# A change to a kernel

A Trainium2 kernel in Tile. Each change is traced through the code before it is run; then its result is given, and at the end why.

## The reference

~~~python
import numpy as np
import jax
import jax.numpy as jnp
def _softmax(x, axis=-1):
    return jax.nn.softmax(x, axis=axis)
def _gelu(x):
    return jax.nn.gelu(x, approximate=True)
def _silu(x):
    return jax.nn.silu(x)
def _sigmoid(x):
    return jax.nn.sigmoid(x)
def _layernorm(x, axis=-1, eps=1e-5):
    m = jnp.mean(x, axis=axis, keepdims=True)
    v = jnp.var(x, axis=axis, keepdims=True)
    return (x - m) / jnp.sqrt(v + eps)
def _scatter_add(tgt, idx, src, axis=0):
    return tgt.at[idx].add(src)
def _segment_sum(src, seg, n):
    return jax.ops.segment_sum(src, seg, n)
kernel_name = 'mk_conv_preact_d2_conv_nchw256_f8a961'
def setup_inputs(seed: int = 0):
    np.random.seed(seed)
    _w = jnp.asarray
    def _rec_inputs():
        import jax
        import jax.numpy as jnp
        _gk = jax.random.key(seed)
        x = -0.0002928 + 1 * jax.random.normal(jax.random.fold_in(_gk, 1), (4, 256, 64, 64), jnp.float32)
        return x
    x = _rec_inputs()
    def _L0_conv_setup():
        import jax, jax.numpy as jnp
        import numpy as np
        from jax import lax
        NUM_HEADS = 8
        HEAD_DIM = 32
        DIM = NUM_HEADS * HEAD_DIM
        SR = 2
        B, H, W = (4, 64, 64)
        key = jax.random.key(seed)
        ks = jax.random.split(key, 6)
        x = jax.random.normal(ks[0], (B, DIM, H, W), dtype=jnp.float32)
        Wq = jax.random.normal(ks[1], (DIM, DIM), dtype=jnp.float32) * (1.0 / np.sqrt(DIM))
        Wk = jax.random.normal(ks[2], (DIM, DIM, SR, SR), dtype=jnp.float32) * (1.0 / np.sqrt(DIM * SR * SR))
        Wv = jax.random.normal(ks[3], (DIM, DIM, SR, SR), dtype=jnp.float32) * (1.0 / np.sqrt(DIM * SR * SR))
        rel_h = jax.random.normal(ks[4], (1, NUM_HEADS, HEAD_DIM, 1, H // SR), dtype=jnp.float32)
        rel_w = jax.random.normal(ks[5], (1, NUM_HEADS, HEAD_DIM, W // SR, 1), dtype=jnp.float32)
        return {'x': x, 'Wq': Wq, 'Wk': Wk, 'Wv': Wv, 'rel_h': rel_h, 'rel_w': rel_w}
    _L0_conv_all = _L0_conv_setup()
    _L0_conv_in = {k: v for k, v in _L0_conv_all.items() if k in ('Wq', 'Wk', 'Wv', 'rel_h', 'rel_w', )}
    del _L0_conv_all
    def _L1_conv_setup():
        import jax, jax.numpy as jnp
        import numpy as np
        from jax import lax
        DIM = 256
        NUM_HEADS = 8
        AREA = 4
        HEAD_DIM = DIM // NUM_HEADS
        def _conv1x1(x, w, b):
            return jnp.einsum('bchw,oc->bohw', x, w) + b[None, :, None, None]
        def _dwconv7(x, w, b):
            y = lax.conv_general_dilated(x, w, window_strides=(1, 1), padding=[(3, 3), (3, 3)], dimension_numbers=('NCHW', 'OIHW', 'NCHW'), feature_group_count=x.shape[1])
            return y + b[None, :, None, None]
        key = jax.random.key(seed)
        ks = jax.random.split(key, 7)
        B, C, H, W = (4, DIM, 64, 64)
        x = jax.random.normal(ks[0], (B, C, H, W), dtype=jnp.float32)
        s = 0.02
        w_qkv = jax.random.normal(ks[1], (3 * C, C), dtype=jnp.float32) * s
        b_qkv = jnp.zeros((3 * C,), dtype=jnp.float32)
        w_pe = jax.random.normal(ks[2], (C, 1, 7, 7), dtype=jnp.float32) * s
        b_pe = jnp.zeros((C,), dtype=jnp.float32)
        w_proj = jax.random.normal(ks[3], (C, C), dtype=jnp.float32) * s
        b_proj = jnp.zeros((C,), dtype=jnp.float32)
        return {'x': x, 'w_qkv': w_qkv, 'b_qkv': b_qkv, 'w_pe': w_pe, 'b_pe': b_pe, 'w_proj': w_proj, 'b_proj': b_proj}
    _L1_conv_all = _L1_conv_setup()
    _L1_conv_in = {k: v for k, v in _L1_conv_all.items() if k in ('w_qkv', 'b_qkv', 'w_pe', 'b_pe', 'w_proj', 'b_proj', )}
    del _L1_conv_all
    return {
        "x": x,
        "L0_conv_Wq": _L0_conv_in["Wq"],
        "L0_conv_Wk": _L0_conv_in["Wk"],
        "L0_conv_Wv": _L0_conv_in["Wv"],
        "L0_conv_rel_h": _L0_conv_in["rel_h"],
        "L0_conv_rel_w": _L0_conv_in["rel_w"],
        "L1_conv_w_qkv": _L1_conv_in["w_qkv"],
        "L1_conv_b_qkv": _L1_conv_in["b_qkv"],
        "L1_conv_w_pe": _L1_conv_in["w_pe"],
        "L1_conv_b_pe": _L1_conv_in["b_pe"],
        "L1_conv_w_proj": _L1_conv_in["w_proj"],
        "L1_conv_b_proj": _L1_conv_in["b_proj"],
    }
def reference(x, L0_conv_Wq, L0_conv_Wk, L0_conv_Wv, L0_conv_rel_h, L0_conv_rel_w, L1_conv_w_qkv, L1_conv_b_qkv, L1_conv_w_pe, L1_conv_b_pe, L1_conv_w_proj, L1_conv_b_proj):
    import jax
    import jax.numpy as jnp
    def _L0_conv_ref(x, Wq, Wk, Wv, rel_h, rel_w):
        import jax, jax.numpy as jnp
        import numpy as np
        from jax import lax
        NUM_HEADS = 8
        HEAD_DIM = 32
        DIM = NUM_HEADS * HEAD_DIM
        SR = 2
        B, H, W = (4, 64, 64)
        b, c, h, w = x.shape
        nh, hd = (NUM_HEADS, HEAD_DIM)
        scale = hd ** (-0.5)
        dn = ('NCHW', 'OIHW', 'NCHW')
        q = jnp.einsum('oc,bchw->bohw', Wq, x).reshape(b, nh, hd, h * w)
        k = lax.conv_general_dilated(x, Wk, window_strides=(SR, SR), padding='VALID', dimension_numbers=dn).reshape(b, nh, hd, -1)
        v = lax.conv_general_dilated(x, Wv, window_strides=(SR, SR), padding='VALID', dimension_numbers=dn).reshape(b, nh, hd, -1)
        attn = jnp.einsum('bhdn,bhdm->bhnm', q, k)
        pos = (rel_h + rel_w).reshape(nh, hd, -1)
        attn = attn + jnp.einsum('bhdn,hdm->bhnm', q, pos)
        attn = jax.nn.softmax(attn * scale, axis=-1)
        out = jnp.einsum('bhdm,bhnm->bhdn', v, attn).reshape(b, c, h, w)
        return out
    def _L1_conv_ref(x, w_qkv, b_qkv, w_pe, b_pe, w_proj, b_proj):
        import jax, jax.numpy as jnp
        import numpy as np
        from jax import lax
        DIM = 256
        NUM_HEADS = 8
        AREA = 4
        HEAD_DIM = DIM // NUM_HEADS
        def _conv1x1(x, w, b):
            return jnp.einsum('bchw,oc->bohw', x, w) + b[None, :, None, None]
        def _dwconv7(x, w, b):
            y = lax.conv_general_dilated(x, w, window_strides=(1, 1), padding=[(3, 3), (3, 3)], dimension_numbers=('NCHW', 'OIHW', 'NCHW'), feature_group_count=x.shape[1])
            return y + b[None, :, None, None]
        B, C, H, W = x.shape
        N = H * W
        nh, hd, area = (NUM_HEADS, HEAD_DIM, AREA)
        Na = N // area
        Ba = B * area
        qkv = _conv1x1(x, w_qkv, b_qkv)
        qkv = qkv.reshape(B, 3 * C, N).transpose(0, 2, 1)
        qkv = qkv.reshape(Ba, Na, nh, 3, hd)
        q = qkv[:, :, :, 0, :]
        k = qkv[:, :, :, 1, :]
        v = qkv[:, :, :, 2, :]
        scale = jnp.asarray(hd, x.dtype) ** (-0.5)
        attn = jnp.einsum('bihd,bjhd->bhij', q, k) * scale
        attn = jax.nn.softmax(attn, axis=-1)
        out = jnp.einsum('bhij,bjhd->bihd', attn, v)
        out = out.reshape(B, N, C)
        v_full = v.reshape(B, N, C)
        out = out.reshape(B, H, W, C).transpose(0, 3, 1, 2)
        v_full = v_full.reshape(B, H, W, C).transpose(0, 3, 1, 2)
        out = out + _dwconv7(v_full, w_pe, b_pe)
        return _conv1x1(out, w_proj, b_proj)
    def _gn(v, G=32, eps=1e-5):
        B_, C_, H_, W_ = v.shape
        g = v.reshape(B_, G, C_ // G, H_, W_)
        m = jnp.mean(g, axis=(2, 3, 4), keepdims=True)
        s = jnp.var(g, axis=(2, 3, 4), keepdims=True)
        return ((g - m) / jnp.sqrt(s + eps)).reshape(v.shape)
    def _ln_c(v, eps=1e-6):
        m = jnp.mean(v, axis=1, keepdims=True)
        s = jnp.var(v, axis=1, keepdims=True)
        return (v - m) / jnp.sqrt(s + eps)
    def _ln_t(v, eps=1e-5):
        m = jnp.mean(v, axis=-1, keepdims=True)
        s = jnp.var(v, axis=-1, keepdims=True)
        return (v - m) / jnp.sqrt(s + eps)
    def _to_tokens(v):
        B_, C_, H_, W_ = v.shape
        return v.reshape(B_, C_, H_ * W_).transpose(0, 2, 1)
    def _from_tokens(t, like):
        B_, C_, H_, W_ = like.shape
        return t.transpose(0, 2, 1).reshape(B_, C_, H_, W_)
    x = x + _L0_conv_ref(_gn(x), L0_conv_Wq, L0_conv_Wk, L0_conv_Wv, L0_conv_rel_h, L0_conv_rel_w)
    x = x + _L1_conv_ref(_gn(x), L1_conv_w_qkv, L1_conv_b_qkv, L1_conv_w_pe, L1_conv_b_pe, L1_conv_w_proj, L1_conv_b_proj)
    return x
~~~

## The kernel

This version passes the check below. Parts that the changes do not touch are left out, as marked.

~~~python
from collections import deque
from contextlib import ExitStack
import concourse.bass as bass
import concourse.tile as tile
from concourse import mybir
from concourse.masks import make_identity
from concourse._compat import with_exitstack
FP = mybir.dt.float32
I32 = mybir.dt.int32
AF = mybir.ActivationFunctionType
ALU = mybir.AluOpType
AX = mybir.AxisListType
P = 128
B, C, HH, WW = 4, 256, 64, 64
N = HH * WW
# ... lines 16 to 18 left out
TA = N // NAREA
RA = HH // NAREA
MK = 1024
NKT = MK // P
CH = 512
NCH = N // CH
# ... lines 25 to 30 left out
TY, TX, NY, XT, NP, TC = 16, 2, 4, WW // 2 + 4, 88, 8
# ... lines 32 to 38 left out
BLOCKS = [("A", b) for b in range(B)] + [("B", b) for b in range(B)]
UNITS = 2 * NCH
PHASES = -(-2 * len(BLOCKS) * UNITS * NKT // 3)
# ... lines 42 to 59 left out
):
# ... lines 61 to 129 left out
    turn = [0]
    def ps_pair(name):
        turn[0] += 1
        return ps_banks(turn[0] % 3, name)
    def ps_side(name):
        if now[0] < 0:
            return ps_pair(name)[:, 0, :]
        return psum.tile([P, CH], FP, tag="side", name=name, bufs=1)
    plan = {}
    def at(g, j, f):
        g, j = g + int(j // NKT), int(j % NKT)
# ... lines 141 to 151 stand in the diff
        next(side[0][1], None)
        if side[0][0] == 0:
# ... lines 154 to 163 stand in the diff
        else:
            quick.append(f)
    stats, norms = {}, {}
    def stats_of(key):
        if key not in stats:
            stats[key] = pool.tile([P, CT, NCH, 6], FP, tag="st", name=f"st_{key[0]}{key[1]}", bufs=2)
        return stats[key]
    def plan_norm(key, g, j):
        name = f"{key[0]}{key[1]}"
        made = {}
        def aggregate():
# ... lines 175 to 178 left out
            for t in range(CT):
                V.bn_aggr(out=mv[:, t, :], in_=stats[key][:, t].rearrange("p c s -> p (c s)"))
# ... lines 181 to 188 left out
        def variances():
# ... lines 190 to 192 left out
            norm = pool.tile([P, 2, CT], FP, tag="norm", name=f"norm_{name}", bufs=8)
            shift, rstd = norm[:, 0, :], norm[:, 1, :]
# ... lines 195 to 197 left out
            norms[key] = shift, rstd
# ... lines 199 to 201 left out
    def normalize(key, dst, src, t, by_vector=False):
        while key not in norms:
            while begun():
                advance()
            quick.popleft()()
        shift, rstd = norms[key]
# ... lines 208 to 213 left out
    def k_tile(key):
        return pool.tile([P, 2, MK], FP, tag="k", name="k_" + "_".join(map(str, key)), bufs=2)
    def v_tile(key):
        return pool.tile([P, NKT, C], FP, tag="v", name="v_" + "_".join(map(str, key)), bufs=2)
# ... lines 218 to 231 left out
    def score_product(out, s, h, cols):
        g, j = divmod(s, NKT)
        rows, unit = slice(HD * h, HD * h + HD), units[g]
# ... lines 235 to 237 left out
    def scores(f):
# ... lines 239 to 246 left out
        if half is not None:
# ... lines 248 to 254 left out
        if half is not None:
# ... lines 256 to 259 left out
        def exp_full(n):
            g, j = divmod(full, NKT)
# ... lines 262 to 267 left out
        def exp_half():
            if half is None:
                return
            (g, j), u = divmod(half[0], NKT), half[1]
# ... lines 272 to 278 left out
    def weighted(s, av, u=None):
        g, j = divmod(s, NKT)
        unit, v = units[g], units[g][3]()
        for h in range(4):
            if u is None:
# ... lines 284 to 287 left out
            T.matmul(
                out, lhsT=v[:, j, unit[0] * P + HD * h : unit[0] * P + HD * h + HD], rhs=rhs,
                start=(j == 0 and not u), stop=(j == NKT - 1), skip_group_check=True,
            )
    def add_up(s, n):
        g = s // NKT
# ... lines 294 to 296 left out
    def divisors(g, *extra):
        dens[g] = ps_side("den") if g < len(units) - 1 else ps_pair("den")[:, 0, :]
        acc = accs.pop(g)
        sets = [lambda h: acc[:, 2 * (h % 2) + h // 2, :]] + [lambda h: made_p[s, h % 2][:, h // 2, :] for s in extra]
        for n, p in enumerate(sets):
# ... lines 302 to 306 left out
    def divide(g, unit):
        if g == len(units) - 1:
            rb = pool.tile([P, CH], FP, tag="p", name="rb", bufs=PB)
            V.reciprocal(rb, dens[g])
            V.tensor_mul(unit[4]()[:, unit[0], :], avs.pop(g), rb)
            spare.extend((dens.pop(g), rb))
# ... lines 313 to 316 left out
        S.copy(den_sb, dens.pop(g))
        G.dma_start(rows, den_sb[0:P:HD, :])
        G.dma_start(few[:, 0, :], rows.rearrange("h (q n) -> (h q) n", n=CH // HD))
        made = {}
        def reciprocals():
            rb = made["rb"] = pool.tile([P, CH], FP, tag="rb", name="rb", bufs=1)
            recs = dram.tile([4, CH], FP, tag="recs", name=f"recs_{g}", bufs=4)
            V.reciprocal(few[:, 1, :], few[:, 0, :])
            V.tensor_reduce(sums[:, :, g], few, AX.X, ALU.add)
            G.dma_start(recs.rearrange("h (q n) -> (h q) n", n=CH // HD), few[:, 1, :])
            for h in range(4):
                G.dma_start(rb[HD * h : HD * h + HD, :], recs[h : h + 1, :].to_broadcast([HD, CH]))
# ... lines 329 to 335 stand in the diff
        return atts[key]
    def plan_a(b, u, prep):
        key = ("A", b)
        early = prep - (5 if b else 0)
        areas = {}
        seen = {}
        def look(c):
            seen[c] = first[c] if b == 0 else load_chunk(b, c, "xs")
        def add_stats(c):
            for t in range(CT):
                V.bn_stats(out=stats_of(key)[:, t, c, :], in_=seen[c][:, t, :])
        taps = {}
        def load(a):
            areas[a] = [first[2 * a + half] if b == 0 else load_chunk(b, 2 * a + half, "xa") for half in range(2)]
        def make_taps(a, n):
            t, i, half = n // 4, n // 2 % 2, n % 2
            if n == 0:
                h = pool.tile([P, CT, TA], FP, tag="h", name=f"taps_{b}_{a}", bufs=3)
                taps[a] = h.rearrange("p t (u w n) -> p t u w n", u=2, w=2)
            normalize(
                key,
                taps[a][:, t, i, :, P * half : P * half + P].rearrange("p w (i j) -> p w i j", j=32),
                areas[a][half].rearrange("p t (i u j w) -> p t u w i j", u=2, w=2, j=32)[:, t, i], t,
                b == 0 and a == 0 and half == 1,
            )
            if n == 7:
                areas.pop(a)
# ... lines 363 to 368 stand in the diff
                product(
                    ps, lhsT=wk0_sb[:, t, 2 * i + w, qd * P : (qd + 1) * P], rhs=taps[a][:, t, i, w],
                    start=(n == 0), stop=(n == 7),
                )
                if n % 2 and n < 7:
                    yield
            S.copy(k[:, qd, a * 256 : (a + 1) * 256], ps)
            if a == NAREA - 1:
                rows = k[:, qd, :].rearrange("p (i j) -> p i j", j=32)
                V.tensor_add(rows, rows, relh_sb[:, qd : qd + 1, :].to_broadcast([P, 32, 32]))
                V.tensor_add(rows, rows, relw_sb[:, qd, :].unsqueeze(2).to_broadcast([P, 32, 32]))
                if qd == 1:
                    ks[key] = k
# ... lines 382 to 387 stand in the diff
                product(
                    ps, lhsT=taps[a][:, t, i, w, m * P : (m + 1) * P], rhs=wv0_sb[:, t, 2 * i + w, :],
                    start=(n == 0), stop=(n == 7),
                )
                if n % 2 and n < 7:
                    yield
            S.copy(v[:, 2 * a + m, :], ps)
            if a == NAREA - 1 and m == 1:
                vs[key] = v
        for c in range(NCH):
            at(early + c // 2, 4 * (c % 2), lambda c=c: look(c))
            at(early + c // 2, 4 * (c % 2) + 3, lambda c=c: add_stats(c))
        plan_norm(key, early + 4 if b != 1 else 0, 1)
        for a in range(NAREA):
# ... lines 402 to 408 stand in the diff
        xcs, hqs, made_q = {}, {}, {}
        def fetch(c):
            hqs[c] = load_chunk(b, c, "hq")
# ... lines 412 to 417 stand in the diff
            for t in range(CT):
                product(
                    ps, lhsT=wq0_sb[:, t, qd * P : (qd + 1) * P], rhs=hq[:, t, :], start=(t == 0), stop=(t == CT - 1)
                )
                if t == 0:
                    yield
            S.copy(made_q[c][:, qd, :], ps)
            if qd == 1:
                qs["A", b, c] = made_q.pop(c)
                hqs.pop(c)
        def load_residual(c):
            xcs[c] = load_chunk(b, c, "xc")
        def add_residual(c):
            V.tensor_add(xcs[c], xcs[c], atts["A", b, c])
        def store_chunk(c):
            xc = xcs.pop(c)
            for t in range(CT):
                V.bn_stats(out=stats_of(("B", b))[:, t, c, :], in_=xc[:, t, :])
            nc.sync.dma_start(xmid[b][c], xc)
        for c in range(NCH):
# ... lines 438 to 444 stand in the diff
            at(g + 4, 2, lambda c=c: store_chunk(c))
        return [
            (
                n % 2,
                lambda n=n: need(qs, ("A", b, n // 2))[:, n % 2, :],
                lambda: need(ks, key),
                lambda: need(vs, key),
                lambda n=n: att_of(("A", b, n // 2)),
            )
            for n in range(UNITS)
        ]
    def plan_b(b, u):
        key = ("B", b)
        hs = {}
        def load(a):
            hs[a] = pool.tile([P, CT, TA], FP, tag="h", name=f"h1_{b}_{a}", bufs=3)
            for half in range(2):
                nc.sync.dma_start(hs[a][:, :, half * CH : (half + 1) * CH], xmid[b][2 * a + half])
        def norm(a, t):
# ... lines 464 to 469 stand in the diff
            for t in range(CT):
                product(
                    ps, lhsT=wqkv_sb[:, t, 1, qd * P : (qd + 1) * P],
                    rhs=hs[a][:, t, half * CH : (half + 1) * CH], start=(t == 0), stop=(t == CT - 1),
                )
                if t == 0:
                    yield
            S.activation(
                k[:, qd, :].rearrange("p (r f t x) -> p t r f x", r=4, f=TX, t=4)[:, 2 * half : 2 * half + 2],
                ps.rearrange("p (t r x f) -> p t r f x", t=2, r=4, f=TX), AF.Identity, bias=bqkv_sb[:, 1, qd : qd + 1],
            )
            if qd == 1 and half == 1:
                ks["B", b, a] = k
        def load_v(a, n):
            vcs[a, n] = pool.tile([P, 2, 4 * TX, XT], FP, tag="vc", name=f"vc_{b}_{a}_{n}", bufs=4)
            nc.sync.dma_start(vcs[a, n], vala[b][a][:, :, 2 * n : 2 * n + 2].rearrange("t c h f x -> (t c) h f x"))
        def make_v(a, n):
            if n == 0:
                kvs["v"] = v_tile(("B", b, a))
            v, vc = kvs["v"], vcs.pop((a, n))
            V.transpose(
                out=v[:, :, 2 * n * HD : 2 * (n + 1) * HD].rearrange("p j (h x) -> p h j x", h=2),
                in_=vc[:, :, :, 1 : 1 + WW // TX],
            )
# ... lines 494 to 499 stand in the diff
            for t in range(CT):
                product(
                    ps, lhsT=wqkv_sb[:, t, 0, qd * P : (qd + 1) * P],
                    rhs=hs[c // 2][:, t, (c % 2) * CH : (c % 2 + 1) * CH],
                    start=(t == 0), stop=(t == CT - 1),
                )
                if t == 0:
                    yield
            S.activation(q[:, qd, :], ps, AF.Identity, bias=bqkv_sb[:, 0, qd : qd + 1])
            if qd == 1:
                qs["B", b, c] = q
        for a in range(NAREA):
# ... lines 512 to 518 stand in the diff
                at(g - 3, 1 + 2 * n, lambda a=a, n=n: load_v(a, n))
                at(g - 2, 1 + 2 * n, lambda a=a, n=n: make_v(a, n))
        for c in range(NCH):
            at(u + 2 * c - 2, 4, lambda c=c: soon_tasks([(2, make_q, c, qd) for qd in range(2)]))
        rest, made_x = {}, {}
        def load_residual(c):
            made_x[c] = chunk_tile(f"xm_{b}_{c}")
            nc.sync.dma_start(made_x[c], xmid[b][c])
        def load_rest(c, t):
            if t == 0:
                rest[c] = chunk_tile(f"cv_{b}_{c}")
            cv = rest[c]
            for y in range(c * RC, (c + 1) * RC):
                n, r = y // TY, TY - 1 - y % TY
                nc.sync.dma_start(
                    cv[:, t, :].rearrange("p (f r x) -> p r f x", f=TX, r=RC)[:, y - c * RC],
                    conv[b][t * P : (t + 1) * P, r * TX : (r + 1) * TX, n, :],
                )
        def by_column(a):
            return a.rearrange("p (f q) -> p q f", f=TX)
        def add_conv(c, ts=range(CT)):
            cv, att = rest[c], atts["B", b, c]
            for t in ts:
                V.scalar_tensor_tensor(
# ... lines 543 to 545 left out
        def project(c, to):
# ... lines 547 to 556 left out
            if to == 1:
                rest.pop(c)
                nc.sync.dma_start(ov[b][:, :, c * CH : (c + 1) * CH], made_x.pop(c))
        def project_last(c):
            cv, xm, ps = rest[c], made_x[c], [ps_pair("ops")[:, 0, :] for _ in range(CT)]
            for t in range(CT):
                if t == CT - 1:
                    divide(len(units) - 1, units[-1])
                    add_conv(c, [t])
                    for n in range(2):
                        V.tensor_reduce(sums[:, n, len(units) - 1 :], spare[n], AX.X, ALU.add)
# ... lines 568 to 572 left out
            within = pool.tile([P, 2 * len(units)], FP, tag="p", name="within", bufs=PB)
# ... lines 574 to 598 left out
        return [
            (
                n % 2,
                lambda n=n: need(qs, ("B", b, n // 2))[:, n % 2, :],
                lambda n=n: need(ks, ("B", b, n // 4)),
                lambda n=n: need(vs, ("B", b, n // 4)),
# ... lines 605 to 608 left out
    def plan_zeros(g):
# ... lines 610 to 621 left out
        def taps():
# ... lines 623 to 630 left out
        def matrices(k, dcs):
            if k not in made:
                made[k] = pool.tile([NP, 2, TY, TX * TC], FP, tag="band", name=f"made_{k}", bufs=2)
            band = made[k]
            for dc in dcs:
                p = NP // 2 * (dc // 2 % 2) + dc % 2
                nc.sync.dma_start(
                    band[p : p + 2 * (TY + 6) - 1 : 2, dc // 4],
                    bass.AP(
                        tensor=bands.tensor, offset=bands.offset + (k * BY * BX + TX + 5 - dc) * TC,
                        ap=[[BX * TC, TY + 6], [BX * TC, TY], [1, TX * TC]],
                    ),
                )
            if TX + 5 in dcs:
                nc.sync.dma_start(mats[k], made.pop(k))
        at(g, 0, zeros)
        at(g, 4, taps)
# ... lines 648 to 654 stand in the diff
            made["h"] = chunk_tile(f"hv_{b}_{c}")
            nc.sync.dma_start(made["h"], xmid[b][c])
        def norm(t):
# ... lines 658 to 665 stand in the diff
                product(
                    ps, lhsT=wqkv_sb[:, tt, 2, t * P : (t + 1) * P], rhs=h[:, tt, :],
                    start=(tt == 0), stop=(tt == CT - 1),
                )
                if tt == 0:
                    yield
            S.activation(
                vout[:, :, :, 1 : 1 + WW // TX], ps.rearrange("p (r x f) -> p r f x", r=RC, f=TX), AF.Identity,
                bias=bqkv_sb[:, 2, t : t + 1],
            )
            for n in range(2):
                nc.sync.dma_start(
                    vala[b][c // 2][2 * (c % 2) + n, :, 4 * t : 4 * t + 4].rearrange("c h f x -> h c (f x)"),
                    vout[:, 4 * n : 4 * n + 4].rearrange("p r f x -> p (r f x)"),
                )
            out = vout.rearrange("p r f x -> p r (f x)")
            for f in range(TX):
                at_row = (1 - f) * (XT - 1)
                nc.sync.dma_start(
                    vals[b][HALO + c * RC : HALO + (c + 1) * RC, f, t * P : (t + 1) * P, :].rearrange("r p x -> p r x"),
                    out[:, :, at_row : at_row + XT],
                )
            if t == CT - 1:
                stored[b, c] = True
# ... lines 690 to 698 stand in the diff
        if not shares:
            return
        b, k = shares[0]
        for c in range(NCH):
            if must:
                need(stored, (b, c))
            elif (b, c) not in stored:
                return
        shares.popleft()
        row, size = C * XT, TC * XT
        if b and (b * (C // TC) + k) % 3 == 2:
            place = const.tile([P, 2 * CT * 4 * C], FP, tag="wkv", name=f"share_{b}_{k}")
            n = 2 * NY * size
            xs = place[:NP, :n].rearrange("p (h y c x) -> p h y c x", h=2, y=NY, c=TC)
            band = place[:NP, n : n + 2 * TY * TX * TC].rearrange("p (h y m) -> p h y m", h=2, y=TY)
# ... lines 714 to 720 stand in the diff
            nc.sync.dma_start(
                xs[p : p + NP // 2, a // 2].rearrange("p y c x -> p y (c x)")[:, :, : size - 3],
                bass.AP(
                    tensor=vals[b].tensor, offset=vals[b].offset + k * size + a,
                    ap=[[row, NP // 2], [TY * TX * row, NY], [1, size - 3]],
                ),
            )
    def convolve(b, n):
# ... lines 729 to 735 stand in the diff
                        T.matmul(
                            ps[HD * m : HD * m + HD, (2 * k + i) * size : (2 * k + i + 1) * size].rearrange(
                                "p (y x) -> p y x", y=NY
                            ),
                            lhsT=band[:, half].rearrange("p y (x c) -> p (y x) c", c=TC)[:, :, 4 * i + m],
                            rhs=xs[:, half, :, 4 * i + m, : WW // TX], start=(half == 0), stop=(half == 1),
                        )
            if k == 0:
                load_share(False)
                yield
        out = pool.tile([P, 4, size], FP, tag="cout", name=f"cout_{b}_{n}", bufs=2)
        S.copy(out.rearrange("p i y -> p (i y)"), ps)
        nc.sync.dma_start(
            conv[b][16 * n : 16 * n + 16].rearrange("(i c) m y x -> (c m) i (y x)", i=4), out
        )
        load_share(False)
        yield
    def plan_conv(b, n, start):
        when = int(start * NKT)
# ... lines 755 to 761 stand in the diff
        if layer == "A":
            units += plan_a(b, u, u - UNITS)
            plan_norm(("B", b), u + UNITS + 2, 3)
        else:
            units += plan_b(b, u)
    plan_zeros(2)
    for b in range(B):
        for c in range(NCH):
            plan_values(b, c, (18.4, 46, 55, 80)[b] + (1.7, 0.8, 1.2, 1.6)[b] * c)
        for n in range(C // 16):
            plan_conv(b, n, (33, 54.5, 67.5, 96.5)[b] + (0.85, 0.75, 0.95, 0.95)[b] * n)
    def do(g, j):
        for f in plan.pop((g, j), []):
            f()
    for g, j in sorted(k for k in plan if k[0] < 0):
        do(g, j)
        while side:
            advance()
    engines = mybir.EngineType
    ctx.enter_context(
        tc.manual_schedule(engines={engines.PE, engines.Activation, engines.DVE, engines.Pool, engines.SP})
    )
    final = len(units) - 1
    av_of, weights_left, sums_left, opened = {}, {}, {}, set()
    to_add, to_divide = deque(), deque()
    def accumulate(s, u):
        g = s // NKT
        if g not in weights_left:
            av_of[g] = psum.tile([P, CH], FP, tag="av", name="av", bufs=1)
            weights_left[g] = 2 * NKT
        weighted(s, av_of[g], u)
        weights_left[g] -= 2 if u is None else 1
        if weights_left[g] <= 2 * (NKT - 1):
            opened.add(g)
    def evict(g):
        if weights_left[g] == 0 and g in av_of:
            avs[g] = pool.tile([P, CH], FP, tag="av", name="av_sb", bufs=2)
            S.copy(avs[g], av_of.pop(g))
    def add_ready():
        for _ in range(len(to_add)):
            s, n = to_add.popleft()
            g = s // NKT
            if s % NKT and g not in opened:
                to_add.append((s, n))
                continue
            if s % NKT and s != last - 1:
                add_up(s, n)
            sums_left[g] = sums_left.get(g, 2 * NKT) - 1
# ... lines 810 to 816 stand in the diff
        return done
    def boundary(parts):
# ... lines 819 to 826 stand in the diff
            full, half = parts_of(f)
            mine = sorted(([half] if half else []) + [(full, None)], key=lambda b: b[0])
        due = bool(to_divide)
        exps[0]()
        add_ready()
        due = bool(to_divide) if f >= PHASES else due
        exps[1]()
        cut = boundary(before)
        for s, u in before[:cut]:
            accumulate(s, u)
# ... lines 837 to 843 stand in the diff
            if g < final:
                divide(g, units[g])
            waiting = 0
        elif cut or waiting > 4 or due or f >= PHASES:
            side_parts(4 if waiting > 8 else 2)
        elif boundary(mine):
            side_parts(1 if begun() else 2 if waiting >= 4 else 0)
        else:
            side_parts(1)
        for s, u in before[cut:]:
            accumulate(s, u)
        add_ready()
        if f >= PHASES:
            side_parts(2)
        if before:
            evict(before[-1][0] // NKT)
        if quick and not begun():
            quick.popleft()()
# ... lines 862 to 867 stand in the diff
class PairUnit:
    def __init__(self, group, qd, s):
        self.group, self.qd, self.s = group, qd, s
@with_exitstack
def general_path(
    ctx: ExitStack,
    tc: tile.TileContext,
    x: bass.AP,
    wq0: bass.AP,
    wk0: bass.AP,
    wv0: bass.AP,
# ... lines 879 to 887 left out
):
# ... lines 889 to 895 left out
    def load_x(b):
        tiles = []
        for a in range(NAREA):
            xt = pool.tile([P, CT, TA], FP, tag="x", name=f"x_{a}", bufs=5)
            nc.sync.dma_start(xt, xv[bass.ds(b, 1)].rearrange("o p t n -> p (o t) n")[:, :, a * TA : (a + 1) * TA])
            tiles.append(xt)
# ... lines 902 to 998 left out
    def v_tile(name):
        v = pool.tile([P, NKT, NH // 2, 3, HD], FP, tag="v", name=name, bufs=2)
        for kt in range(NKT):
# ... lines 1002 to 1005 left out
    def spread_heads(tiles, cols, ps, bias):
        for i in range(4):
            dst = tiles[i % 2][64 * (i // 2) : 64 * (i // 2) + 32, cols]
            rows = slice(32 * i, 32 * i + 32)
            if bias is None:
# ... lines 1011 to 1057 left out
    def weighted(u, av, kt, p):
        for i in range(2):
            T.matmul(
                av[64 * i : 64 * i + 64, :], lhsT=u.v[:, kt, 2 * u.qd + i, u.s : u.s + 2, :],
                rhs=p[:, i, :], start=(kt == 0), stop=(kt == NKT - 1),
# ... lines 1063 to 1071 left out
    def attend(groups, side):
        units = [PairUnit(g, g % 2, s) for g in range(len(groups)) for s in range(2)]
# ... lines 1074 to 1076 left out
        open_unit(units[0])
        for n in range(8):
            max_item(units[0], n)
        max_join(units[0])
        max_rows(units[0])
        for ui, u in enumerate(units):
            nx = units[ui + 1] if ui + 1 < len(units) else None
            u.v, u.att = u.v_of(), u.att_of()
            av = psum.tile([P, CH], FP, tag="av", name="av", bufs=1)
            todo = side.get(ui, [])
            done = 0
            before = None
            for j in range(NKT):
                p = probs(u, j)
                if nx is not None:
# ... lines 1092 to 1099 left out
                if before is not None:
                    weighted(u, av, j - 1, before)
                before = p
                upto = (len(todo) * (j + 1)) // NKT
                for f in todo[done:upto]:
                    f()
                done = upto
            weighted(u, av, NKT - 1, before)
# ... lines 1108 to 1110 left out
    def layer0(b, xs):
        st = stats_tile(f"st0")
        for a in range(NAREA):
            for half in range(2):
                add_stats(st, xs[a], a, half)
# ... lines 1116 to 1118 left out
        for a in range(NAREA):
            h = pool.tile([P, CT, RP * WW], FP, tag="h", name=f"h_0kv_{a}", bufs=2)
            taps = h[:, :, :TA].rearrange("p t (u w n) -> p t u w n", u=2, w=2)
            pixels = xs[a].rearrange("p t (i u j w) -> p t u w i j", u=2, w=2, j=32)
            for t in range(CT):
                for u in range(2):
                    V.tensor_scalar(
                        taps[:, t, u].rearrange("p w (i j) -> p w i j", j=32), pixels[:, t, u],
                        mean[:, t : t + 1], rstd[:, t : t + 1], ALU.subtract, ALU.mult,
                    )
            for qd in range(2):
                ps = ps_any(f"k0ps_{a}_{qd}", True)[:, :256]
                for n in range(8):
                    t, u, w = n // 4, n // 2 % 2, n % 2
                    T.matmul(
                        ps, lhsT=wk0_sb[:, t, 2 * u + w, qd * P : (qd + 1) * P],
                        rhs=taps[:, t, u, w], start=(n == 0), stop=(n == 7),
# ... lines 1136 to 1146 left out
            for m in range(2):
                ps = ps_any(f"v0ps_{a}_{m}", True)[:, :C]
                for n in range(8):
                    t, u, w = n // 4, n // 2 % 2, n % 2
                    T.matmul(
                        ps, lhsT=taps[:, t, u, w, m * P : (m + 1) * P],
# ... lines 1153 to 1156 left out
        hs, qs, atts = {}, {}, {}
        def make_h(a):
            hs[a] = normed(xs, mean, rstd, a * RA, (a + 1) * RA, f"0_{a}")
        def make_q(g, wide=False):
            c, qd = g // 2, g % 2
            qs[g] = pair_tiles("q", CH, 4, f"q0_{g}")
            project_heads(
                qs[g], slice(0, CH), wq0_sb[:, :, qd * P : (qd + 1) * P], hs[c // 2],
# ... lines 1165 to 1170 left out
        def add_residual(c):
            a, half = c // 2, c % 2
            xc = xs[a][:, :, half * CH : (half + 1) * CH]
            G.tensor_tensor(xc, xc, atts[c], ALU.add)
        def finish(c):
            add_stats(st1, xs[c // 2], c // 2, c % 2)
# ... lines 1177 to 1180 left out
        side = {u: [] for u in range(2 * ngroups)}
        for a in range(1, NAREA):
            side[8 * a - 4].append(lambda a=a: make_h(a))
        for g in range(1, ngroups):
            side[2 * g - 2].append(lambda g=g: make_q(g))
        for c in range(7):
            side[4 * c + 4].append(lambda c=c: add_residual(c))
            side[4 * c + 5].append(lambda c=c: finish(c))
        make_h(0)
        make_q(0, True)
        attend(groups, side)
# ... lines 1192 to 1194 left out
    def layer1(b, xs, st):
        mean, rstd = group_stats(st, f"1")
        hs, qs, ks, vs, atts, pads, accs = {}, {}, {}, {}, {}, {}, {}
        def rows_of(a):
            return max(0, a * RA - HALO), min(HH, (a + 1) * RA + HALO)
        def make_h(a):
            hs[a] = normed(xs, mean, rstd, *rows_of(a), f"1_{a}")
# ... lines 1202 to 1204 left out
        def make_q(g, wide=False):
            a, half, qd = g // 4, g // 2 % 2, g % 2
            qs[g] = pair_tiles("q", CH, 4, f"q1_{g}")
            project_heads(
                qs[g], slice(0, CH), wqkv_sb[:, :, 0, qd * P : (qd + 1) * P], hs[a],
                own(a, half * CH, CH), bqkv_sb[:, 0, qd : qd + 1], f"q1ps_{g}", wide,
            )
        def make_k(a, qd, half, wide=False):
            if half == 0:
                ks[a, qd] = k_tiles(f"k1_{a}_{qd}")
            project_heads(
                ks[a, qd], slice(half * CH, (half + 1) * CH), wqkv_sb[:, :, 1, qd * P : (qd + 1) * P],
                hs[a], own(a, half * CH, CH), bqkv_sb[:, 1, qd : qd + 1],
                f"k1ps_{a}_{qd}_{half}", wide,
            )
        def make_v(a, m, wide=False):
# ... lines 1221 to 1223 left out
            for n in range(2):
                for t in range(CT):
                    T.matmul(
                        ps[:, n * C : (n + 1) * C], lhsT=hs[a][:, t, own(a, (2 * m + n) * P, P)],
# ... lines 1228 to 1234 left out
        def make_pad(a, t):
# ... lines 1236 to 1239 left out
            for lo in range(r0, r1, 8):
# ... lines 1241 to 1243 left out
                for tt in range(CT):
                    T.matmul(
                        ps[:, :n], lhsT=wqkv_sb[:, tt, 2, t * P : (t + 1) * P],
                        rhs=hs[a][:, tt, (lo - r0) * WW : (hi - r0) * WW],
# ... lines 1248 to 1275 left out
        def finish(a, half):
# ... lines 1277 to 1281 left out
            for to in range(CT):
# ... lines 1283 to 1288 left out
                V.scalar_tensor_tensor(
                    o[:, to, :], ps, bproj_sb[:, to : to + 1], xs[a][:, to, cols], ALU.add, ALU.add
# ... lines 1291 to 1301 left out
        side = {u: [] for u in range(2 * ngroups)}
        for a in range(NAREA):
            u0 = 8 * a
            if a > 0:
                side[u0 - 4].append(lambda a=a: make_h(a))
                for half in range(2):
                    side[u0 - 3].append(lambda a=a, half=half: make_k(a, 0, half))
                for m in range(4):
                    side[u0 - 2 + m // 2].append(lambda a=a, m=m: make_v(a, m))
                for half in range(2):
                    side[u0 - 1 + half].append(lambda a=a, half=half: finish(a - 1, half))
            for half in range(2):
                side[u0].append(lambda a=a, half=half: make_k(a, 1, half))
        for g in range(1, ngroups):
            side[2 * g - 2].append(lambda g=g: make_q(g))
        for a in range(NAREA):
            u0 = 8 * a
            for t in range(CT):
                side[u0 + 1].append(lambda a=a, t=t: make_pad(a, t))
            for n in range(49):
                side[u0 + 2 + n // 10].append(lambda a=a, n=n: tap(a, n))
# ... lines 1323 to 1328 left out
        attend(groups, side)
        for half in range(2):
            finish(NAREA - 1, half)
    with tc.For_i(0, B, 1) as b:
        xs = load_x(b)
        layer1(b, xs, layer0(b, xs))
def two_attention_layers(tc: tile.TileContext, *args: bass.AP):
    nc = tc.nc
    with tc.tile_pool(name="verdict", bufs=1) as pool:
        bad = pool.tile([1, 1], I32, name="bad")
        direct_path(tc, *args, bad)
# ... lines 1340 to 1342 left out
        with tc.If(count > 0):
            general_path(tc, *args)
# ... lines 1345 to 1347 left out
):
# ... lines 1349 to 1367 left out
    args = [
        nc.dram_tensor(f"in_{k}", v.shape, mybir.dt.from_np(v.dtype), kind="ExternalInput").ap()
        for k, v in given.items()
    ]
    args.append(nc.dram_tensor("out_0", (B, C, N), FP, kind="ExternalOutput").ap())
    with tile.TileContext(nc) as tc:
        two_attention_layers(tc, *args)
    r = run_bass_kernel_spmd(nc, [{f"in_{k}": v for k, v in given.items()}], core_ids=[0])
    return np.asarray(r.results[0]["out_0"]).reshape(B, C, HH, WW)
~~~

## The check

Each version is built for the chip and then run in the instruction-level simulator with its race detector on. The run must end, and the outputs must be finite and agree with the reference within bounds. A version can fail by a data race, a semaphore race, a deadlock, NaN or inf, wrong values, a read of memory that it has not written, or a refusal by the build. The simulator fills memory that was never written with NaN and refuses most reads of bytes that still belong to an earlier tile. Tile gives a tile its slot at its first write; tiles of one tag take their slots in the order in which the code first writes them, while other ready work may be reordered; a deadlock over slots is found when the kernel is built.

## Change 1, to the kernel above

~~~diff
--- before.py
+++ after.py
@@ -141,11 +141,25 @@
         plan.setdefault((g, j), []).append(f)
     side, quick = deque(), deque()
     now, last = [-1], len(BLOCKS) * UNITS * NKT
-    def task(parts, f, *args):
-        side.append([parts, f(*args), False])
+    phase = [0]
+    def task(parts, f, *args, ready=None):
+        side.append([parts, f(*args), False, ready])
+    def choose():
+        if begun():
+            return
+        for n, (_, _, _, ready) in enumerate(side):
+            if ready is None or ready():
+                side.rotate(-n)
+                mine = side.popleft()
+                side.rotate(n)
+                side.appendleft(mine)
+                return True
+        return False
+    def waiting_parts():
+        return sum(parts for parts, _, started, ready in side if started or ready is None or ready())
     def soon_tasks(tasks):
         for n, (parts, f, *args) in enumerate(tasks):
-            side.insert((1 if side and side[0][2] else 0) + n, [parts, f(*args), False])
+            side.insert((1 if side and side[0][2] else 0) + n, [parts, f(*args), False, None])
     def advance():
         side[0][0] -= 1
         side[0][2] = True
@@ -154,10 +168,20 @@
             side.popleft()
     def need(made, key):
         while key not in made:
+            choose()
             advance()
         return made[key]
     def begun():
         return bool(side) and side[0][2]
+    norms_left = deque()
+    def later(token, f):
+        if now[0] < 0:
+            f()
+        else:
+            norms_left.append((token, f))
+    def settle(token):
+        while any(t == token for t, _ in norms_left):
+            norms_left.popleft()[1]()
     def soon(f):
         if now[0] < 0:
             f()
@@ -329,7 +353,7 @@
         def multiply():
             V.tensor_mul(unit[4]()[:, unit[0], :], avs.pop(g), made["rb"])
         at(*((g + 2, 0) if g < len(units) - 2 else (g + 1, 6)), reciprocals)
-        at(*((g + 3, 0) if g < len(units) - 3 else (g + 2, 6) if g < len(units) - 2 else (g + 2, 0)), multiply)
+        at(g + 2, 6 if g < len(units) - 2 else 0, multiply)
     def att_of(key):
         if key not in atts:
             atts[key] = pool.tile([P, CT, CH], FP, tag="att", name="att_" + "_".join(map(str, key)), bufs=1)
@@ -363,6 +387,7 @@
         def make_k(a, qd):
             if "k" not in taps:
                 taps["k"] = k_tile(key)
+            settle(("taps", b, a))
             k, ps = taps["k"], ps_side(f"k0ps_{b}_{a}_{qd}")[:, :256]
             for n in range(8):
                 t, i, w = n // 4, n // 2 % 2, n % 2
@@ -382,6 +407,7 @@
         def make_v(a, m):
             if "v" not in taps:
                 taps["v"] = v_tile(key)
+            settle(("taps", b, a))
             v, ps = taps["v"], ps_side(f"v0ps_{b}_{a}_{m}")[:, :C]
             for n in range(8):
                 t, i, w = n // 4, n // 2 % 2, n % 2
@@ -402,7 +428,7 @@
             g = prep + (2 + 3.4 * a if b else 6 + 2.2 * a)
             at(0, int(NKT * (g - 1.6)), lambda a=a: load(a))
             for n in range(8):
-                at(0, int(NKT * (g - 1.1)) + n, lambda a=a, n=n: make_taps(a, n))
+                at(0, int(NKT * (g - 1.1)) + n, lambda a=a, n=n: later(("taps", b, a), lambda: make_taps(a, n)))
             for n in range(2):
                 at(0, int(NKT * (g + 0.6 * n)), lambda a=a, n=n: task(4, make_k, a, n))
                 at(0, int(NKT * (g + 0.6 * n + 1.2)), lambda a=a, n=n: task(4, make_v, a, n))
@@ -412,6 +438,7 @@
         def norm_chunk(c, t):
             normalize(key, hqs[c][:, t, :], hqs[c][:, t, :], t)
         def make_q(c, qd):
+            settle(("hq", b, c))
             if qd == 0:
                 made_q[c] = pool.tile([P, 2, CH], FP, tag="q", name=f"q0_{b}_{c}", bufs=2)
             hq, ps = hqs[c], ps_side(f"q0ps_{b}_{c}_{qd}")
@@ -438,7 +465,7 @@
             g = u + 2 * c
             at(g - 3, 4, lambda c=c: fetch(c))
             for t in range(CT):
-                at(g - 2, 1 + 2 * t, lambda c=c, t=t: norm_chunk(c, t))
+                at(g - 2, 1 + 2 * t, lambda c=c, t=t: later(("hq", b, c), lambda: norm_chunk(c, t)))
             at(g - 2, 4, lambda c=c: soon_tasks([(2, make_q, c, qd) for qd in range(2)]))
             at(g + 3, 0, lambda c=c: load_residual(c))
             at(g + 4, 1, lambda c=c: add_residual(c))
@@ -464,6 +491,7 @@
             normalize(key, hs[a][:, t, :], hs[a][:, t, :], t)
         kvs, vcs = {}, {}
         def make_k(a, qd, half):
+            settle(("hs", b, a))
             if qd == 0 and half == 0:
                 kvs["k"] = k_tile(("B", b, a))
             k, ps = kvs["k"], ps_side(f"k1ps_{b}_{a}_{qd}_{half}")
@@ -494,6 +522,7 @@
             if n == 3:
                 vs["B", b, a] = v
         def make_q(c, qd):
+            settle(("hs", b, c // 2))
             if qd == 0:
                 kvs["q"] = pool.tile([P, 2, CH], FP, tag="q", name=f"q1_{b}_{c}", bufs=2)
             q, ps = kvs["q"], ps_side(f"q1ps_{b}_{c}_{qd}")
@@ -512,7 +541,7 @@
             g = u + 4 * a
             at(g - 6, 3, lambda a=a: load(a))
             for t in range(CT):
-                at(g - 5, 2 + 3 * t, lambda a=a, t=t: norm(a, t))
+                at(g - 5, 2 + 3 * t, lambda a=a, t=t: later(("hs", b, a), lambda: norm(a, t)))
             for n in range(4):
                 at(g - 4, 1 + 4 * n, lambda a=a, n=n: task(2, make_k, a, n // 2, n % 2))
             for n in range(4):
@@ -648,7 +677,7 @@
         for k in range(C // TC):
             for n in range(TX + 6):
                 at(g + 1, 6 * k + n, lambda k=k, n=n: matrices(k, [n]))
-    stored = {}
+    stored, written = {}, [-9, -9]
     def plan_values(b, c, start):
         made = {}
         def load():
@@ -658,8 +687,10 @@
             normalize(("B", b), made["h"][:, t, :], made["h"][:, t, :], t)
         def values(t):
             vout = pool.tile([P, RC, TX, XT], FP, tag="vout", name=f"vout_{b}_{c}_{t}", bufs=2)
+            written.append(phase[0])
             V.memset(vout[:, :, :, 0], 0.0)
             V.memset(vout[:, :, :, 1 + WW // TX :], 0.0)
+            settle(("hv", b, c))
             h = made["h"]
             ps = ps_side(f"vals_ps_{b}_{c}_{t}")
             for tt in range(CT):
@@ -690,9 +721,9 @@
         when = int(start * NKT)
         at(0, when - 3, load)
         for t in range(CT):
-            at(0, when + 5 + t, lambda t=t: norm(t))
+            at(0, when + 5 + t, lambda t=t: later(("hv", b, c), lambda: norm(t)))
         for t in range(CT):
-            at(0, when + 7, lambda t=t: task(2, values, t))
+            at(0, when + 7, lambda t=t: task(2, values, t, ready=lambda: written[-2] + 4 <= phase[0]))
     loaded = {}
     shares = deque((b, k) for b in range(B) for k in range(C // TC))
     def load_share(must):
@@ -714,7 +745,7 @@
         else:
             band = pool.tile([NP, 2, TY, TX * TC], FP, tag="band", name=f"band_{b}_{k}", bufs=2)
             xs = pool.tile([NP, 2, NY, TC, XT], FP, tag="rows", name=f"rows_{b}_{k}", bufs=2)
-        loaded[b, k] = band, xs
+        loaded[b, k] = band, xs, phase[0]
         nc.sync.dma_start(band, mats[k])
         for a in range(4):
             p = NP // 2 * (a % 2)
@@ -729,7 +760,7 @@
         size = NY * WW // TX
         ps = ps_side(f"conv_ps_{b}_{n}")
         for k in range(2):
-            band, xs = loaded.pop((b, 2 * n + k))
+            band, xs, _ = loaded.pop((b, 2 * n + k))
             for i in range(2):
                 for half in range(2):
                     for m in range(4):
@@ -755,7 +786,9 @@
         room = 3 if b else 2
         for _ in range(room if n == 0 else 0):
             at(0, when - 8, lambda: len(loaded) < room and load_share(True))
-        at(0, when, lambda: task(2, convolve, b, n))
+        def ready():
+            return all(k in loaded and loaded[k][2] + 4 <= phase[0] for k in ((b, 2 * n), (b, 2 * n + 1)))
+        at(0, when, lambda: task(2, convolve, b, n, ready=ready))
     units = []
     for i, (layer, b) in enumerate(BLOCKS):
         u = i * UNITS
@@ -810,7 +843,9 @@
             if sums_left[g] == 0:
                 to_divide.append(g)
     def side_parts(budget):
-        mine, done = side[0] if side else None, 0
+        if not choose() and not begun():
+            return 0
+        mine, done = side[0], 0
         while done < budget and side and side[0] is mine:
             advance()
             done += 1
@@ -819,8 +854,8 @@
         return next((n for n in range(1, len(parts)) if parts[n][0] // NKT != parts[0][0] // NKT), 0)
     f = step = 0
     before = []
-    while f < PHASES or before or plan or side or quick or to_add or to_divide:
-        now[0] = step
+    while f < PHASES or before or plan or side or quick or norms_left or to_add or to_divide:
+        now[0], phase[0] = step, f
         exps = scores(f) if f < PHASES else [lambda: None] * 3
         mine = []
         if f < PHASES:
@@ -837,7 +872,7 @@
         if cut:
             evict(before[0][0] // NKT)
         exps[2]()
-        waiting = sum(n for n, *_ in side)
+        waiting = waiting_parts()
         if due and not begun():
             g = to_divide.popleft()
             divisors(g, *([last - 1] if g == final else []))
@@ -862,6 +897,8 @@
         while step < -(-3 * (f + 1) // 2):
             do(*divmod(step, NKT))
             step += 1
+        if norms_left:
+            norms_left.popleft()[1]()
         before = mine
         to_add.extend((s, n) for s, u in mine for n in ((0, 1) if u is None else (2 + u,)))
         f += 1
~~~

### Trace

1. The diff, hunk by hunk.
 - `task` gains `ready`. `choose` moves the first ready task to the head, and `waiting_parts` counts only ready ones. Entries of `side` become four long.
 - `need` calls `choose` before `advance`. `norms_left`, `later` and `settle` are new.
 - `multiply` moves from `(g + 3, 0)` to `(g + 2, 6)` for most units (tags `rb`, `av`, `att`).
 - `make_k`, `make_v`, `make_q` and `values` call `settle`. The normalisations of taps, `hq`, `hs` and `hv` go through `later`.
 - `written` gates `values` (tag `vout`, bufs=2). `loaded` carries a phase that gates `convolve` (tags `band`, `rows`, `wkv`).
 - `side_parts` calls `choose`, and the main loop keeps `phase`, drains `norms_left` and waits for it to empty. No tile shape, tag, bufs, PSUM bank or engine operand changes.

2. Does `choose` permute correctly? With side [a, b, c, d] and n=2, `rotate(-2)` gives [c, d, a, b], `popleft` leaves [d, a, b], `rotate(2)` gives [a, b, d], and `appendleft` gives [c, a, b, d]. With n=0 nothing changes. It mutates inside an enumeration but returns at once. Both places that build entries, `task` and `soon_tasks`, write four fields, and `advance` uses only fields 0 to 2. When a task is begun, `choose` returns None and `side_parts` goes on through `not begun()` being false. A begun task therefore keeps the head, and the single `side` PSUM slot (bufs=1) is never shared by two half-done products.

3. Is a normalisation traced before each matmul that reads it? `later` queues while `now[0] >= 0`, else runs at once, so the preparation with negative steps is as before. `make_taps` is queued under `("taps", b, a)`, and `make_k` and `make_v` both settle that token before touching `taps[a]`. `hq` is settled in A's `make_q`, `hs` in B's `make_k` and `make_q`, and `hv` in `values` before `h = made["h"]`. Tokens match in all four families. Enqueue precedes the task: taps at g-1.1 with the task at g, `hq` at (g-2, 1) and (g-2, 3) with tasks at (g-2, 4), `hv` at when+5 and +6 with tasks at when+7. `areas.pop(a)` at n=7 and `hqs.pop(c)` come after the settled uses.

4. Can `settle` re-enter a running generator? `normalize` runs `while begun(): advance()` when its key is not in `norms`. Inside a task body that would call `next` on the executing generator and raise. So the key must not be missing while a task settles. For ("A",1): `plan_norm` at (0,1), first taps entry at step int(8*0.9)=7, task at 16. For ("B",0): last `store_chunk` at (18,2), `plan_norm` at step 147, first `hv` normalisation at 152, task at 154. ("A",2): norm at unit 15, taps at step 135. ("B",1), ("B",2), ("B",3): norms at units 34, 50, 66 against values at 46, 55, 80.
 Each loop also pops one queued entry from main context at phase end, after `do`. There `normalize` may finish the begun task and pop `quick` legally. The close cases are ("A",1) and ("B",0). At step 152 the earlier entries, `hq` at 145 and 147 and taps at 135 to 142, have had about three to ten phases to drain. The first entry of the key thus goes out in main context before a task can meet it.

5. Does the gated `convolve` find its data? `loaded.pop((b, 2*n+k))` raises if a share is absent, and `need` can advance an unready head. For b=0, room is 2: shares 0 and 1 are forced at when-8, and each convolve pops two and loads two. For b>0, room 3 holds 2n, 2n+1, 2n+2. Convolve n loads 2n+3 after its first pop and 2n+4 after its second. At a batch change `len(loaded) < room` may force only one new share when the last two of the old batch remain, and the late convolve then loads the rest, whose `stored` is already complete. Since shares load in order, tasks stay in order and a forced head has its shares. The readiness test is a timing preference only, and PSUM and SBUF waits still come from Tile.

6. Does the gating starve anything? `phase[0]` is `f`, which grows past PHASES, so `+ 4 <= phase[0]` turns true. `written` starts at [-9, -9], and entry -2 is the previous user of the vout slot. The termination test includes `norms_left`, with one popped per phase.

7. Can delay put a DRAM reader before its writer? `load_rest` reads `conv[b]`, and `load_v` reads `vala`. For b=0 convolves are planned from 33 to 45.75. Room 2 needs about 5 phases each against 4.5 planned, so roughly 8 phases of lag accumulate, with B0 starting at unit 64. For b=1 the plan ends at 65.75 against 80, and for b=2 at 81.75 against 96. For b=3 each step is 7.6 steps, about 5 phases, against a minimum of 4. It ends at 110.75 against 112, and the output of unit 113 is divided at (115, 6). The plan line for `load_rest` is left out; about two to four units remain. Values for b=3 end near 92 and `load_v` begins at 109. For b=1, pairs come every 6.4 steps (4.3 phases) against a gate of 4, so the lag does not grow.

8. Is `multiply` still after its inputs and before its consumers? `reciprocals` at (g+2, 0) creates `made["rb"]`, and `multiply` at (g+2, 6) follows in the same plan. For the second unit of chunk c this is (u+2c+3, 6), before `add_residual` at (u+2c+4, 1). For g = len-2 the pair stays (g+1, 6) and (g+2, 0), and g = len-3 keeps (g+2, 6). An earlier release of `avs` and `rb` can only ease their slots.

9. Do later reads hold slots too long? `h` has three slots. A's taps live about 3 units at spacing 3.4, and B's `hs` about 6 to 7 at spacing 4, so two are live. Taps are now first written later, which shortens their life. The `hv` chunk lives about ten steps plus the gate at spacing 6.4 or more; the bufs of `chunk_tile` are left out, so a DMA queued on SP behind a held chunk cannot be fully counted. `norm` has bufs=8 for eight keys, so delayed readers keep theirs.

10. Forecast. The riskiest new access is the tensor engine's read of data whose normalisation is now queued, and the matching `settle` token in each task closes it. Re-entry into a generator is closed by the norm times of step 4, and the convolve data by step 5. What remains is slot pressure from the delayed `values` and `convolve`, a possible deadlock over chunk slots, and after that the margin of `load_rest` in the last batch. Neither follows from the printed lines, so a pass is the likelier result.

Verdict before the run: it passes the check (chance of passing: 75 in 100).

### Result

The version produced NaN or inf.

~~~text
NonfiniteError: conv_3_125 has 3072 nan elements, 37.5%
~~~

## Trying a fix

The message names `conv_3_125`, so `conv[3]`; 125 is likely a tile number. 3072 of 8192 elements (37.5%) are NaN. One `load_rest` DMA reads 128 channels × `TX` 2 × 32 columns = 8192 elements, and 3072 is 48 channels, the output of three `convolve` calls. The load was therefore traced before three convolves of its channel half. Only trace order links reader to writer, so Tile has no write to wait for. The change set this off with `ready=ready` on the convolve task: an unready task is skipped by `choose` and not counted by `waiting_parts`. Step 7 raised this margin and then accepted it. The repair must make the reader demand its producers, as `need(stored, ...)` does for shares. Replanning would guess at margins. `load_v` is covered by the share loads, which demand every `stored` chunk long before it.

~~~diff
--- before.py
+++ after.py
@@ -555,4 +555,6 @@
             nc.sync.dma_start(made_x[c], xmid[b][c])
         def load_rest(c, t):
+            for n in range(8 * t, 8 * t + 8):
+                need(convolved, (b, n))
             if t == 0:
                 rest[c] = chunk_tile(f"cv_{b}_{c}")
@@ -678,5 +680,5 @@
             for n in range(TX + 6):
                 at(g + 1, 6 * k + n, lambda k=k, n=n: matrices(k, [n]))
-    stored, written = {}, [-9, -9]
+    stored, written, convolved = {}, [-9, -9], {}
     def plan_values(b, c, start):
         made = {}
@@ -780,4 +782,5 @@
             conv[b][16 * n : 16 * n + 16].rearrange("(i c) m y x -> (c m) i (y x)", i=4), out
         )
+        convolved[b, n] = True
         load_share(False)
         yield
~~~

Each half of `conv[b]` holds eight convolves of 16 channels, and `load_rest` now traces them all before its DMAs, so Tile sees the writes. The convolves stay in order, so a forced head finds its shares. The risks are an empty `side` if a convolve is planned after the load, which the passing version makes unlikely, and a burst of tasks that shifts slot use. The left-out plan lines keep some doubt, but a pass is likely. Chance of passing: 86 in 100.

The patched version passed the check.

The pass confirms that the late tracing of the convolves caused the NaN; it does not show how much margin was missing, and the patched version was not run on a chip. The patch cures the fault. A forced `convolve` gives up its four-phase gate. `load_share(True)` runs only while `len(loaded) < room`, and `load_share(False)` demands nothing, so the try's statement that the share loads demand every `stored` chunk holds only for the forced ones; `need(stored, ...)` in `load_v` would be firmer.

## Why change 1 failed

Tile takes dependencies from traced order, so a later write cannot feed an earlier read. Before the change `side` ran in queue order and no share's age held a convolve back, and that order with the planned distance kept the writers first; no demand did. A chip would also read memory before its producer, so stale data would enter the output: harm, by the traced order.

The trace in hindsight. Step 7 asked the right question and closed it on averages: "about 5 phases, against a minimum of 4" for b=3, leaving "two to four units". It assumed a convolve starts once its gate opens. `choose` takes the first ready task, parts are limited by `side_parts`, and each late convolve loads the next one's share later, so delay can pass down the chain. The printed `load_rest` has no `need`, unlike the reads of `ks`, `vs` and `qs`; that showed that no demand bounds the lag.

The 6.4 steps that step 7 counts for b=1 are the spacing of the `values` pairs in `plan_values`, and for those the count is right. It made no such count for the b=1 convolves, which come every 0.75 x 8 = 6 steps, exactly 4 phases, with no slack.

Step 5 is false in "The readiness test is a timing preference only": it changes which access is traced first. Step 6 shows a gate eventually opens, not that it opens before the reader. Step 10 named this margin but ranked slot deadlock first; the patched version ends without that deadlock.

To carry over. When a change lets queued producer tasks be skipped until ready, check that every consumer traced at a fixed time demands their completion, or that the worst lag, not the average one, ends before it; an average spacing above the gate does not bound the lag.
